# A change to a kernel

A Trainium2 kernel in raw Bass for eight cores. Each change is traced through the code before it is run; then its result is given, and at the end why.

## The inputs

From the reference program:

~~~python
kernel_name = 'mk_prb_d1_jaxref_2048_7d9f79'
def setup_inputs(seed: int = 0):
    np.random.seed(seed)
    _w = jnp.asarray
    def _L0_attn_setup():
        import jax, jax.numpy as jnp
        import numpy as np
        C = 8.0
        B, S, D = (4, 4096, 2048)
        key = jax.random.key(seed)
        k1, k2, k3, k4 = jax.random.split(key, 4)
        x = jax.random.normal(k1, (B, S, D), dtype=jnp.float32)
        std = 1.0 / np.sqrt(D)
        Wa = jax.random.normal(k2, (D, D), dtype=jnp.float32) * std
        Wx = jax.random.normal(k3, (D, D), dtype=jnp.float32) * std
        ba = jnp.zeros((D,), dtype=jnp.float32)
        bx = jnp.zeros((D,), dtype=jnp.float32)
        u = jax.random.uniform(k4, (D,), minval=0.9, maxval=0.999, dtype=jnp.float32)
        Lam = -jnp.log(u ** (-1.0 / C) - 1.0)
        return {'x': x, 'Wa': Wa, 'Wx': Wx, 'ba': ba, 'bx': bx, 'Lam': Lam}
    _L0_attn_in = _L0_attn_setup()
    def _L0_ffn_setup():
        import jax, jax.numpy as jnp
        import numpy as np
        RANK = 64
        SCALING = 1.0 / RANK
        TEMPERATURE = 1.0
        key = jax.random.key(seed)
        k_x, k_a, k_b, k_w = jax.random.split(key, 4)
        B_, S, D = (4, 2048, 2048)
        E, R, O = (8, RANK, 2048)
        x = jax.random.normal(k_x, (B_, S, D), dtype=jnp.float32)
        A = jax.random.normal(k_a, (E, R, D), dtype=jnp.float32) * (1.0 / np.sqrt(D))
        Bw = jax.random.normal(k_b, (E, O, R), dtype=jnp.float32) * 0.02
        Wr = jax.random.normal(k_w, (E, D), dtype=jnp.float32) * (1.0 / np.sqrt(D))
        br = jnp.zeros((E,), dtype=jnp.float32)
        return {'x': x, 'A': A, 'B': Bw, 'Wr': Wr, 'br': br}
    _L0_ffn_in = _L0_ffn_setup()
    _d = {
        "L0_attn_x": _L0_attn_in["x"],
        "L0_attn_Wa": _L0_attn_in["Wa"],
        "L0_attn_Wx": _L0_attn_in["Wx"],
        "L0_attn_ba": _L0_attn_in["ba"],
        "L0_attn_bx": _L0_attn_in["bx"],
        "L0_attn_Lam": _L0_attn_in["Lam"],
        "L0_ffn_A": _L0_ffn_in["A"],
        "L0_ffn_B": _L0_ffn_in["B"],
        "L0_ffn_Wr": _L0_ffn_in["Wr"],
        "L0_ffn_br": _L0_ffn_in["br"],
    }
    _x0 = _d["L0_attn_x"]
    _d["L0_attn_x"] = jax.random.normal(jax.random.fold_in(jax.random.key(seed), 1), (8, 2048, 2048), dtype=_x0.dtype)
    del _x0
    return _d
~~~

## The kernel

This version passes the check below. Parts that the changes do not touch are left out, as marked.

~~~python
import numpy as np
from contextlib import ExitStack
import concourse.bass as bass
import concourse.mybir as mybir
from concourse.bass_utils import run_bass_kernel_spmd
F32 = mybir.dt.float32
BF16 = mybir.dt.bfloat16
F16 = mybir.dt.float16
AF = mybir.ActivationFunctionType
ALU = mybir.AluOpType
AX = mybir.AxisListType.X
S = 2048
D = 2048
EPS = 1e-5
XS = 128.0
class Sem:
    def __init__(self, handle, name, marks, known):
        self.h = handle
        self.n = 0
        self.known = known
        self.at = marks.setdefault(name, {})
    def up(self, *key, by=1):
        self.n += by
        self.at[key] = self.n
        return self.h
    def __getitem__(self, key):
        key = key if isinstance(key, tuple) else (key,)
        return self, self.at[key] if self.known else self.at.get(key, 0)
class Eng:
    def __init__(self, e):
        self.e = e
        self.met = {}
    def wait_ge(self, *marks):
        for sem, v in marks:
            if self.met.get(id(sem), 0) < v:
                self.met[id(sem)] = v
                self.e.wait_ge(sem.h, v)
UNITS = 16
NR = 4
LA = 3
EU = (-2, -1)
XCOMBO = {"P1": 0, "P6": 1, "P7": 2, "P4": 3, "P2": 4, "P5": 5, "P3": 6}
SOURCE = {"P1": "A11", "P2": "A12", "P6": "S2", "P5": "S1", "P7": "S3",
          "P3": "S4", "P4": "A22"}
XD, WB, YB0 = 16, 6, 7
MADE = {"T1": (5, (("B12", 1), (0, -1))), "T3": (2, ((6, 1), ("B12", -1))),
        "T2": (1, ((2, 1), (0, 1))), "X3": (3, ((4, 1), (1, -1)))}
def items():
    out = [(0, u, n) for n in ("P1", "P2") for u in EU]
    for c in range(2):
        out += [(c, u, n) for n in ("P6", "P5", "P7", "P3", "P4") for u in EU]
        out += [(c, 0, "P1"), (c, 0, "P2")]
        for u in range(UNITS):
            y, last = u % 2 == 1, u == UNITS - 1
            out.append((c, u, "P6"))
            out += [(c, u, "H0")] if y else []
            out.append((c, u, "P5"))
            out += [(c, u, "H1")] if y else []
            out.append((c, u, "P7"))
            out += [(c, u, "H2")] if y else []
            out += [] if last else [(c, u + 1, "P1")]
            out += [(c, u, "H3")] if y else []
            out.append((c, u, "P3"))
            out += [(1, -2, "P1")] if last and c == 0 else []
            out.append((c, u, "P4"))
            if not last:
                out.append((c, u + 1, "P2"))
            elif c == 0:
                out += [(1, -2, "P2"), (1, -1, "P1"), (1, -1, "P2")]
    return out
ITEMS = items()
NP = len(ITEMS)
AT = {it: q for q, it in enumerate(ITEMS)}
# ... lines 74 to 92 left out
ROLE = roles()
GATED = [(0, 0), (0, 1), (1, 0), (1, 1), (0, 2), (0, 3), (1, 2), (1, 3)]
SPLITS = ((0, (0, 4)), (3, (6,)), (0, (5, 3)), (2, (2, 1)))
def extras():
    before, after = {}, {}
    def put(where, q, *step):
        where.setdefault(q, []).append(step)
    for c in range(2):
        put(before, AT[c, -1, "P7"], "router", c, 0)
        put(before, AT[c, -1, "P3"], "gates", c, 0)
        put(before, AT[c, -2, "P4"], "router", c, 1)
        q = AT[c, 0, "P1"]
        put(before, q, "gates", c, 1)
        for n in range(8):
            put(after, q + n - 1, "rows", c, n)
            put(before, q + n, "gated", c, n)
        for hp in range(8):
            put(after, AT[c, 2 * hp, "P6"], "bt load", c, hp)
    q = AT[0, 1, "P1"]
    for n in range(32):
        put(before, q + n * 6 // 7, "later load", n)
        put(after, q + n * 6 // 7 + 1, "later sum", n)
    put(after, q + 28, "roots")
    for hh, q in ((0, q + 29), (1, q + 79)):
        put(after, q, "diagonals", hh)
        put(before, q + 1, "spread", hh, 0)
        put(before, q + 2, "spread", hh, 1)
        put(before, q + 3, "land", 8 * hh)
        for kt in range(8):
            r, s = q + 5 + 6 * kt, 8 * hh + kt
            for k in range(4):
                put(after, r + k, "build", s, k)
            put(before, r + 2, "keep", s, 0)
            put(before, r + 2, "keep", s, 1)
            put(before, r + 4, "keep", s, 2)
            put(before, r + 4, "keep", s, 3)
            if kt < 7:
                put(before, r + 4, "land", s + 1)
    last = UNITS - 1
    for name, parts in (("P1", ((0, 0),)), ("P2", ((4, 0),)), ("P6", ((1, 0), (1, 1))),
                        ("P5", ((5, 0),)), ("H1", ((0, 1), (5, 1))), ("P7", ((2, 0), (2, 1))),
                        ("H2", ((4, 1),)), ("P3", ((6, 0), (6, 1))), ("P4", ((3, 0), (3, 1)))):
        for j, h in parts:
            put(after, AT[0, last, name] + 1, "reload", j, h)
    return before, after
def plan():
    steps = []
    add = steps.append
    before, after = extras()
    def item(q, combine=True, prep=True):
        if combine:
            add(("combine", q + LA + 1))
        steps.extend(before.get(q, ()))
        add(("product", q))
        if prep:
            add(("prep", q + LA))
        steps.extend(after.get(q, ()))
        add(("post", q))
    add(("constants",))
    for tb in range(2):
        for n in range(XD):
            add(("x load", tb, n))
    for name in ("A11", "A12"):
        for u in EU:
            add(("load", 0, u, name))
    for u in EU:
        for name in ("A21", "A22"):
            add(("load", 0, u, name))
    add(("mean", 0))
    for n in range(XD):
        add(("centre", 0, n))
    add(("scale", 0))
    add(("mean", 1))
    for kt in range(8):
        add(("norm", 0, kt))
    for n in range(XD):
        add(("centre", 1, n))
    add(("prep", 0))
    for kt in range(8, 16):
        add(("norm", 0, kt))
    add(("prep", 1))
    add(("scale", 1))
    add(("norm", 1, 0))
    add(("norm", 1, 8))
    item(0, False, False)
    add(("prep", 2))
    item(1, False, False)
    for kt in range(9):
        if kt < 7:
            add(("norm", 1, kt + 1))
            add(("norm", 1, kt + 9))
        for name, k in (("T1", kt), ("T2", kt - 1), ("T3", kt), ("X3", kt - 1)):
            if 0 <= k < 8:
                add(("made", name, k))
        if kt == 2:
            add(("prep", 3))
        if kt == 4:
            add(("combine", 4))
        if kt == 6:
            add(("combine", 5))
            add(("prep", 4))
    item(2, False)
    for q in range(3, NP):
        item(q)
    return steps
def program(marks, known):
    nc = bass.Bass("TRN2", target_bir_lowering=False)
    def din(name, shape, dt=F32):
        return nc.dram_tensor(name, shape, dt, kind="ExternalInput").ap()
    xin = din("x", [S, D])
    xT = din("xT", [D, S])
    wu = din("wu", [18, 4, 128, 1024])
# ... lines 205 to 213 left out
    out = nc.dram_tensor("out", [D, S], F32, kind="ExternalOutput").ap()
    hgd = nc.dram_tensor("hgd", [2, 4, 128, 2048], BF16, kind="Internal").ap()
    xd = nc.dram_tensor("xd", [7, 128, 8, 2, 512], F16, kind="Internal").ap()
    top = ExitStack()
    def sem(name):
        return Sem(top.enter_context(nc.semaphore(name)), name, marks, known)
    def sb(name, shape, dt=F32):
        return top.enter_context(nc.sbuf_tensor(name, shape, dt))
    ident = sb("identf", [128, 128])
    ones = sb("onesf", [128, 128])
# ... lines 224 to 249 left out
    ring = [sb(f"ring{j}", [128, 2048], BF16) for j in range(NR)]
# ... lines 251 to 255 left out
    bank = [top.enter_context(nc.psum_tensor(f"pb{j}", [128, 512], F32))
            for j in range(8)]
    cst_in = sem("cst_in")
# ... lines 259 to 261 left out
    x_in = [[sem(f"x_in{tb}_{n}") for n in range(16)] for tb in range(2)]
# ... lines 263 to 271 left out
    pe_stat, pe_made, pe_spread, pe_gate, pe_prod, pe_y = (
        sem(n) for n in ("pe_stat", "pe_made", "pe_spread", "pe_gate", "pe_prod", "pe_y"))
    act_x, act_g, act_w, act_r = (sem(n) for n in ("act_x", "act_g", "act_w", "act_r"))
    pool_x, pool_g, pool_w = (sem(n) for n in ("pool_x", "pool_g", "pool_w"))
    dve_s, dve_x, dve_g, dve_w, dve_r = (
        sem(n) for n in ("dve_s", "dve_x", "dve_g", "dve_w", "dve_r"))
    steps = plan()
    def ks(kt):
        return slice(kt * 128, kt * 128 + 128)
    def tcols(c, tb):
        return slice(c * 1024 + tb * 512, c * 1024 + tb * 512 + 512)
    def half(t, j):
        return t[:, j * 512:j * 512 + 512]
    def xc(j, kt, lo=False):
        o = kt * 1024 + (512 if lo else 0)
        return xs[j][:, o:o + 512]
    def x32(j, kt):
        return xs[j][:, kt * 1024:kt * 1024 + 1024].bitcast(F32)
    def source(tb, n):
        return ch[n][:] if tb else x32(1 if n < 8 else 3, n % 8)
    wb = [w[:] for w in wf] + [aux[:], btb[:].bitcast(F32)]
    auxh = [half(aux, o) for o in range(2)]
    T = [half(pa, i) for i in range(5)]
    BMT = T[0]
    DIAG = [[pa[:, 512 + 512 * w + 128 * i:640 + 512 * w + 128 * i] for i in range(4)]
            for w in range(2)]
    LT = [pa[:, 512 + 256 * i:768 + 256 * i] for i in range(4)]
    PAIR = [pa[:, 1536 + 512 * i:2048 + 512 * i].bitcast(F16).rearrange(
        "p (s w n) -> p s w n", s=2, w=2) for i in range(2)]
    sign16 = T[4].bitcast(BF16)
    SIGN = {1: sign16[:, 256:384], -1: sign16[:, 384:512]}
    MB, VB, TMPB = (4, 6), (5, 7), (4, 6, 5)
    RB, GB = (4, 5), (6, 7)
    C_, SCB, YB = 3, 2, (4, 5, 6, 7)
    S1B, S2B, XSB = ch[0], ch[1], ch[13]
    AB, IB, SB = [ch[j] for j in (2, 3, 4, 5)], [ch[j] for j in (6, 6, 7, 8)], ch[9:13]
    HT = {(0, 0): T[0], (1, 0): T[1], (0, 1): T[2], (1, 1): T[3], (2, 1): ch[6][:],
          (3, 1): ch[7][:], (2, 0): ch[8][:], (3, 0): ch[9][:]}
    LG, GX = (ch[10], ch[11]), (ch[12], ch[13])
    SG = [ch[14][:].bitcast(BF16), ch[15][:].bitcast(BF16)]
    def rt(c, hp, blk):
        j = blk if c or hp == 7 else blk % 2
        return (ch[14][:], ch[15][:], T[3], T[4])[j], rt_in[j]
    def rt_before(c, hp, blk):
        if hp == 0 and c == 0:
            return gating_done(0)
        if hp == 0:
            return gating_done(1)
        if c == 0 and hp == 7 and blk >= 2:
            return kept(15)
        return (dve_r["out", c, hp - 1, blk if c else 2 + blk % 2],)
    def wr_view(o):
        return bass.AP(wrhl, o, [[512, 128], [32, 16], [1, 8]])
    wr_src = bass.AP(pa, 4 * 512, [[2816, 128], [8, 16], [1, 8]])
    def tiles(first, step, n=2):
        return bass.AP(pa, 512 + 256 * first, [[2816, 128], [256 * step, n], [1, 256]])
    all_tiles = bass.AP(pa, 512, [[2816, 128], [512, 2], [256, 2], [1, 256]])
    all_means = bass.AP(pa, 0, [[2816, 128], [256, 2], [0, 2], [1, 256]])
    all_scales = bass.AP(bank[SCB], 0, [[512, 128], [256, 2], [0, 2], [1, 256]])
    def split_source(m):
        first, slots = SPLITS[m]
        return tiles(first, 1, len(slots))
    def split_into(m, w):
        return PAIR[m % 2][:, 0:len(SPLITS[m][1]), w, :]
    def kept(s):
        return [pair_out[m % 2][n][s, m] for m in (2, 3) for n in range(2)]
    def g4(t):
        return bass.AP(t, 0, [[32, 128], [8, 4], [1, 8]])
    def g4b(t):
        return bass.AP(t, 0, [[4, 128], [1, 4], [0, 8]])
    def g4s(t, o):
        return bass.AP(t, o, [[32, 128], [8, 4]])
    def hilo(q):
        r = ring[q % NR]
        return r[:, 0:1024], r[:, 1024:2048]
    def split_of(c, j, kt):
        if c:
            return (slot_in[j][kt // 4][j],)
        return act_x["hi", j, kt], (pool_x if j in (0, 4, 6, "B12") else dve_x)["lo", j, kt]
    def weight_of(q):
        return act_w["hi", q], pool_w["lo", q]
    def used(q):
        return (pe_y if ITEMS[q][2][0] == "H" else pe_prod)[q]
    def gating_done(c):
        return (act_g["hi", c, 7], pool_g["lo", c, 7], hg_out[0][c, 6], hg_out[1][c, 7],
                pe_gate["rows", c, 7], dve_g["gated", c, 7])
    def before(c, hp):
        return (c, hp - 1) if hp else (c - 1, 7)
    def weight_source(c, u, name):
        src = SOURCE[name]
        if src[0] == "A":
            again = u < 0 and src == "A22"
            return (wb_in[ROLE[c, u][src]]["again" if again else src, c, u],)
        return (dve_w[src, c, u],)
    NAME = {j: name for name, j in XCOMBO.items()}
    def sync_program(sync):
        q = Eng(sync)
        def load(c, u, name, key=None):
            r = ROLE[c, u][name]
            blk = ("A11", "A12", "A21", "A22").index(name)
            sync.dma_start(wb[r], wu[u + 2, blk]).then_inc(
                wb_in[r].up(key or name, c, u, by=16), 16)
        def residual(c, hp, blk):
            t, t_in = rt(c, hp, blk)
            sync.dma_start(t, xT[ks(hp + 8 * (blk // 2)), tcols(c, blk % 2)]).then_inc(
                t_in.up(c, hp, blk, by=16), 16)
        def store(c, hp, blk):
            q.wait_ge(dve_r["out", c, hp, blk])
            sync.dma_start(out[ks(hp + 8 * (blk // 2)), tcols(c, blk % 2)],
                           SB[blk][:]).then_inc(y_out[blk].up(c, hp, by=16), 16)
        def prep(i):
            if i >= NP:
                return
            c, u, name = ITEMS[i]
            n, s, last = u + 1, i % NR, u == UNITS - 1
            if name[0] == "H":
                kb = int(name[1])
                q.wait_ge(used(i - NR), *[hg_out[m % 2][c, m] for m in range(8)
                                          if GATED[m][1] == kb])
                sync.dma_start(ring[s][:], hgd[c, kb]).then_inc(hg_in[s].up(i, by=16), 16)
            elif u < 0:
                if name == "P5":
                    q.wait_ge(*weight_of(i))
                    load(c, u, "A22", "again")
                elif name == "P7":
                    q.wait_ge(*weight_of(i))
                    load(c, 0, "A21" if n == 0 else "A12")
                elif name == "P3" and n < 0:
                    q.wait_ge(*weight_of(i))
                    load(c, 0, "A22")
                elif name == "P3":
                    q.wait_ge(*weight_of(AT[c, -1, "P6"]), dve_w["S4", c, -1])
                    load(c, 0, "A11")
            elif last and c == 1:
# ... lines 406 to 409 left out
            elif name == "P5":
                q.wait_ge(*weight_of(i))
                load(1, -2, "A12") if last else load(c, n, "A11")
            elif name == "P7":
                q.wait_ge(dve_w["S3", c, u], dve_w["S2", c, u], *weight_of(AT[c, u, "P1"]))
                load(1, -1, "A11") if last else load(c, n, "A12")
                q.wait_ge(*weight_of(i))
                load(1, -1, "A12") if last else load(c, n, "A21")
            elif name == "P3":
                q.wait_ge(dve_w["S4", c, u], *weight_of(AT[c, u, "P6"]))
                load(1, -2, "A21") if last else load(c, n, "A22")
                if last:
                    q.wait_ge(*weight_of(i))
                    load(1, -2, "A22")
            elif name == "P4" and last:
                q.wait_ge(*weight_of(i))
                load(1, -1, "A21")
        def post(i):
            c, u, name = ITEMS[i]
            hp, last = u // 2, u == UNITS - 1
# ... lines 430 to 523 left out
    def tensor_program(tensor):
# ... lines 525 to 541 left out
        def y(i):
# ... lines 543 to 546 left out
            for o in range(2):
# ... lines 548 to 550 left out
                for tb in range(2):
# ... lines 552 to 562 left out
                    if kb == 3:
                        mm.then_inc(pe_y.up("y", c, hp, blk), 1)
            if kb == 3:
                pe_y.at[i,] = pe_y.n
            else:
                mm.then_inc(pe_y.up(i), 1)
        def bank_before(c, u, name):
            if name == "P6":
# ... lines 571 to 587 left out
            return dve_r["add", c, u - 1, "P3"] if name == "P2" else dve_r["add", c, u, "P2"]
        def product(i):
            c, u, name = ITEMS[i]
            if name[0] == "H":
# ... lines 592 to 599 left out
            j = XCOMBO[name]
            q.wait_ge(*weight_of(i))
            free = bank_before(c, u, name)
            if free:
                q.wait_ge(free)
            for kt in range(8):
                q.wait_ge(*split_of(c, j, kt))
                for n, (w, lo_x) in enumerate(((hi, False), (hi, True), (lo, False))):
                    mm = tensor.matmul(bank[b][:], w[:, ks(kt)], xc(j, kt, lo_x),
                                       start=(start and kt == 0 and n == 0),
                                       stop=(stop and kt == 7 and n == 2),
                                       skip_group_check=True)
            mm.then_inc(pe_prod.up(i), 1)
        made, earlier_made = 0, {}
        for step in steps:
            k, a = step[0], step[1:]
            if k == "mean":
                tb = a[0]
                q.wait_ge(cst_in["ones"])
                for n in range(XD):
                    q.wait_ge(x_in[tb][n]["x"])
                    mm = tensor.matmul(bank[MB[tb]][:], ones[:], source(tb, n), start=(n == 0),
                                       stop=(n == XD - 1), skip_group_check=True)
                mm.then_inc(pe_stat.up("mean", tb), 1)
            elif k == "centre":
                tb, n = a
                q.wait_ge(act_x["square", tb, n])
                tensor.matmul(bank[VB[tb]][:], ones[:], T[n % 4], start=(n == 0),
                              stop=(n == XD - 1), skip_group_check=True).then_inc(
                    pe_stat.up("square", tb, n), 1)
            elif k == "made":
                name, kt = a
                b = TMPB[made % 3]
                if made < 3:
                    q.wait_ge((dve_x["centred", 0, 15], dve_x["centred", 1, 15],
                               dve_x["norm", 0, 15])[made], dve_x["signs"])
                else:
                    q.wait_ge(*earlier_made[made % 3])
                j, terms = MADE[name]
                for n, (src, sign) in enumerate(terms):
                    q.wait_ge(*split_of(0, src, kt))
                    s = 1 if src == "B12" else src
                    for lo in (False, True):
                        mm = tensor.matmul(bank[b][:], SIGN[sign], xc(s, kt, lo),
                                           start=(n == 0 and not lo),
                                           stop=(n == len(terms) - 1 and lo),
                                           skip_group_check=True)
                mm.then_inc(pe_made.up(name, kt), 1)
                earlier_made[made % 3] = split_of(0, j, kt)
                made += 1
            elif k == "spread":
                hh, w = a
                q.wait_ge(dve_x["diagonals", hh], cst_in["ones"])
                if w:
                    q.wait_ge(act_x["spread", hh])
                else:
                    q.wait_ge(dve_x["n", 7] if hh else dve_r["add", 0, -2, "P3"])
                for i in range(4):
                    mm = tensor.matmul(bank[SCB][:, ks(i)], ones[:], DIAG[w][i],
                                       start=True, stop=True, skip_group_check=True)
                mm.then_inc(pe_spread.up(hh, w), 1)
            elif k == "router":
                router(*a)
            elif k == "gates":
# ... lines 664 to 667 left out
                for j in range(4):
                    mm = tensor.matmul(bank[GB[tb]][:, j * 8:j * 8 + 8], LG[tb][:, ks(j)],
                                       selr[:], start=True, stop=True, skip_group_check=True)
                mm.then_inc(pe_gate.up("logits", c, tb), 1)
            elif k == "gated":
                c, n = a
                q.wait_ge(dve_g["rows", c, n])
                q.wait_ge(dve_g["gated", c, n - 2] if n > 1 else dve_g["lt", c, n])
                for j in range(4):
                    mm = tensor.matmul(bank[GB[n % 2]][:, ks(j)], GX[n % 2][:, ks(j)], ident[:],
                                       start=True, stop=True, skip_group_check=True)
                mm.then_inc(pe_gate.up("rows", c, n), 1)
            elif k == "product":
                product(*a)
    def scalar_program(scalar):
        q = Eng(scalar)
        def split(j, kt, src):
            scalar.activation(xc(1 if j == "B12" else j, kt), src, AF.Copy).then_inc(
                act_x.up("hi", j, kt), 1)
        def sig(c, u, blk, src, bias, ht):
            dst = (IB if u % 2 else AB)[blk]
            scalar.activation(dst[:], src, AF.Sigmoid, bias=bias[:, ht:ht + 1],
                              scale=1.0 / XS).then_inc(act_r.up("sig", c, u, blk), 1)
        def copy(i):
            c, u, name = ITEMS[i]
            q.wait_ge(pe_prod[i])
            if u < 0:
# ... lines 695 to 702 left out
                elif name == "P4":
                    q.wait_ge(*split_of(0, 3, 7))
            else:
                dst, v, last = {"P1": (S1B, u - 1, "P7"), "P6": (S2B, u - 1, "P3"),
# ... lines 707 to 710 left out
                elif c:
                    q.wait_ge(dve_r["add", 0, 15, last])
            scalar.activation(dst, bank[u % 2][:], AF.Copy).then_inc(
                act_r.up("copy", c, u, name), 1)
        def post(i):
            c, u, name = ITEMS[i]
            if name in ("P1", "P6", "P7") or (u < 0 and name == "P4"):
# ... lines 718 to 749 left out
            if not isx and name in ("P5", "P3"):
# ... lines 751 to 754 left out
                else:
                    q.wait_ge(*weight_of(AT[c, -1, "P4"]))
                scalar.activation(btb[:, o * 1024:o * 1024 + 512], auxh[o], AF.Copy).then_inc(
                    act_w.up("bt", c, hp, o), 1)
            if name == "P4":
# ... lines 760 to 771 left out
        def pair(s, m):
            q.wait_ge(dve_x[("n", s) if m < 2 else ("X3", s)])
            if m > 1:
                q.wait_ge(*[pair_out[m % 2][n][s, m - 2] for n in range(len(SPLITS[m - 2][1]))])
            elif s:
                q.wait_ge(*[pair_out[m][n][s - 1, m + 2] for n in range(2)])
            scalar.activation(split_into(m, 0), split_source(m), AF.Copy).then_inc(
                act_x.up("pair", s, m), 1)
        made = 0
        for step in steps:
            k, a = step[0], step[1:]
            if k == "constants":
# ... lines 784 to 789 left out
                q.wait_ge(act_x["e"])
                scalar.activation(lam[:], cng[:], AF.Ln, bias=1.0).then_inc(act_x.up("ln"), 1)
                q.wait_ge(act_x["ln"])
                scalar.activation(cng[:], lam[:], AF.Copy, scale=-8.0).then_inc(
                    act_x.up("decay"), 1)
                q.wait_ge(wr_in["wr"], dve_x["router zero"])
                scalar.activation(wr_view(0), wr_src, AF.Copy).then_inc(act_x.up("router"), 1)
            elif k == "centre":
                tb, n = a
                q.wait_ge(dve_x["centred", tb, n])
                if n >= 4:
                    q.wait_ge(pe_stat["square", tb, n - 4])
                elif tb:
                    q.wait_ge(pe_stat["square", 0, 12 + n])
                scalar.activation(T[n % 4], source(tb, n), AF.Square).then_inc(
                    act_x.up("square", tb, n), 1)
            elif k == "scale":
                tb = a[0]
                q.wait_ge(pe_stat["square", tb, XD - 1], dve_x["eps"])
                scalar.activation(bank[VB[tb]][:], bank[VB[tb]][:], AF.Sqrt,
                                  bias=epsb[:, 1:2], scale=1.0 / XS ** 2).then_inc(
                    act_x.up("root", tb), 1)
            elif k == "norm":
                tb, n = a
                q.wait_ge(dve_x["norm", tb, n])
                kt = n % 8
                if tb == 1 and n < 8:
                    q.wait_ge(*split_of(0, 0, kt))
                split((0 if n < 8 else 4) if tb == 0 else ("B12" if n < 8 else 6), kt,
                      source(tb, n))
            elif k == "made":
                name, kt = a
                j = MADE[name][0]
                q.wait_ge(pe_made[name, kt])
                if name == "X3":
                    q.wait_ge(*split_of(0, 4, kt))
                split(j, kt, bank[TMPB[made % 3]][:])
                made += 1
            elif k == "roots":
# ... lines 829 to 833 left out
            elif k == "spread":
                hh, w = a
                if w == 0:
                    q.wait_ge(pe_spread[hh, 0])
                    if hh:
                        q.wait_ge(dve_x["n", 7])
                    scalar.activation(BMT, bank[SCB][:], AF.Copy).then_inc(
                        act_x.up("spread", hh), 1)
            elif k == "build":
# ... lines 843 to 849 left out
            elif k == "router":
# ... lines 851 to 854 left out
                else:
                    q.wait_ge(*split_of(0, 3, 7))
                scalar.activation(LG[tb][:], bank[RB[tb]][:], AF.Copy).then_inc(
                    act_g.up("logits", c, tb), 1)
            elif k == "gates":
# ... lines 860 to 890 left out
    def vector_program(vector):
        q = Eng(vector)
        def add(i):
            c, u, name = ITEMS[i]
            if u < 0:
                e = u + 2
                t = {"P2": T[e], "P7": ch[6 + e][:], "P3": T[2 + e]}[name]
                q.wait_ge(pe_prod[AT[c, u, "P5"] if name == "P7" else i],
                          act_r["copy", c, u, {"P2": "P1", "P7": "P7", "P3": "P6"}[name]])
                vector.tensor_tensor(t, t, bank[2 + e][:], ALU.add).then_inc(
                    dve_r.up("add", c, u, name), 1)
                return
            isx = u % 2
            s, b, blk = {"P2": (S1B, C_, 0), "P7": (S1B, C_, 3), "P3": (S2B, C_, 1)}[name]
            dst = (IB if isx else AB)[blk]
            hp = u // 2
            q.wait_ge(pe_prod[AT[c, u, "P5"] if name == "P7" else i],
                      act_r["copy", c, u, {"P2": "P1", "P7": "P7", "P3": "P6"}[name]])
            if isx and hp == 0:
                q.wait_ge(*gating_done(c))
            if isx and name == "P3":
                q.wait_ge(dve_r["scan", c, hp, 0])
            elif hp > 0 or c:
                q.wait_ge(dve_r["scan", *before(c, hp), 1 if isx and name == "P2" else blk])
            vector.tensor_tensor(dst[:], s[:], bank[b][:], ALU.add).then_inc(
                dve_r.up("add", c, u, name), 1)
# ... lines 917 to 961 left out
        def finish(c, hp, blk):
            sf = SB[blk]
            t, t_in = rt(c, hp, blk)
            q.wait_ge(pe_y["y", c, hp, blk], dve_r["scan", c, hp, blk | 1])
            if blk % 2 and c == 0:
                q.wait_ge(dve_r["carry", hp + 8 * (blk // 2)])
            vector.tensor_tensor(sf[:], sf[:], bank[YB[blk]][:], ALU.add).then_inc(
                dve_r.up("y", c, hp, blk), 1)
            q.wait_ge(dve_r["y", c, hp, blk], t_in[c, hp, blk])
            vector.tensor_tensor(sf[:], sf[:], t, ALU.add).then_inc(
                dve_r.up("out", c, hp, blk), 1)
        def post(i):
            c, u, name = ITEMS[i]
            hp, isx = u // 2, u % 2
# ... lines 976 to 1008 left out
        def combine(i):
            if i >= NP:
                return
            c, u, name = ITEMS[i]
            r = ROLE[c, u]
            a11, a12, a21, a22, s1, s2 = (
                wb[r[n]] for n in ("A11", "A12", "A21", "A22", "S1", "S2"))
            def s3():
                q.wait_ge(dve_w["S1", c, u], wb_in[r["A11"]]["A11", c, u])
                vector.tensor_tensor(a21, a11, a21, ALU.subtract).then_inc(
                    dve_w.up("S3", c, u), 1)
            if name == "P6":
                q.wait_ge(wb_in[r["A21"]]["A21", c, u], wb_in[r["A22"]]["A22", c, u])
                if u > 0:
                    q.wait_ge(*weight_of(AT[c, u - 1, "P3"]))
                elif u == 0:
                    q.wait_ge(*weight_of(AT[c, -1, "P3"]))
                vector.tensor_tensor(s1, a21, a22, ALU.add).then_inc(
                    dve_w.up("S1", c, u), 1)
                if u < 0:
                    s3()
                    q.wait_ge(dve_w["S3", c, u], *weight_of(AT[c, u, "P1"]))
                elif u > 0:
                    q.wait_ge(*weight_of(AT[c, u - 1, "P4"]))
                else:
                    q.wait_ge(*weight_of(AT[c, -2, "P4"]))
                q.wait_ge(dve_w["S1", c, u], wb_in[r["A11"]]["A11", c, u])
                vector.tensor_tensor(s2, s1, a11, ALU.subtract).then_inc(
                    dve_w.up("S2", c, u), 1)
            elif name == "P7" and u >= 0:
                s3()
            elif name == "P3":
                q.wait_ge(dve_w["S2", c, u], *weight_of(AT[c, u, "P2"]))
                vector.tensor_tensor(a12, a12, s2, ALU.subtract).then_inc(
                    dve_w.up("S4", c, u), 1)
        def build(s, kk):
            if kk == 0:
                hh = s // 8
                q.wait_ge(land_in[0]["land", s], land_in[1]["land", s], act_x["spread", hh])
                vector.tensor_tensor(all_tiles, all_tiles, all_means, ALU.subtract).then_inc(
                    dve_x.up("c", s), 1)
                q.wait_ge(dve_x["c", s], pe_spread[hh, 1])
                vector.tensor_tensor(all_tiles, all_tiles, all_scales, ALU.mult).then_inc(
                    dve_x.up("n", s), 1)
            elif kk == 2:
                q.wait_ge(dve_x["n", s], act_x["pair", s, 0], pool_x["pair", s, 0])
                vector.tensor_tensor(tiles(0, 2), tiles(2, 1), tiles(0, 2), ALU.subtract
                                     ).then_inc(dve_x.up("T1 T3", s), 1)
                q.wait_ge(dve_x["T1 T3", s], act_x["pair", s, 1], pool_x["pair", s, 1])
                vector.tensor_tensor(LT[3], LT[3], LT[0], ALU.subtract).then_inc(
                    dve_x.up("T2", s), 1)
                q.wait_ge(dve_x["T2", s])
                vector.tensor_tensor(LT[1], LT[1], LT[3], ALU.subtract).then_inc(
                    dve_x.up("X3", s), 1)
        def stats(tile, piece, src, *key):
            if piece == 0 and tile:
                q.wait_ge(dve_s["aggr", tile - 1])
            vector.bn_stats(st6[:, 6 * piece:6 * piece + 6], src).then_inc(dve_s.up(*key), 1)
            if piece == 3:
                q.wait_ge(dve_s[key])
                vector.bn_aggr(mv[:, 2 * tile:2 * tile + 2], st6[:]).then_inc(
                    dve_s.up("aggr", tile), 1)
        made = 0
        for step in steps:
            k, a = step[0], step[1:]
            if k == "constants":
# ... lines 1075 to 1077 left out
                q.wait_ge(id_in["ident"])
                vector.tensor_copy(SIGN[1], ident[:]).then_inc(dve_x.up("sign"), 1)
                vector.tensor_scalar(SIGN[-1], ident[:], -1.0, None, ALU.mult).then_inc(
                    dve_x.up("signs"), 1)
                q.wait_ge(wr_in["wr"], act_x["router"])
                vector.tensor_tensor(wr_view(8), wr_src, wr_view(0), ALU.subtract).then_inc(
                    dve_x.up("router"), 1)
            elif k == "centre":
                tb, n = a
                q.wait_ge(pe_stat["mean", tb])
                v = source(tb, n)
                vector.tensor_tensor(v, v, bank[MB[tb]][:], ALU.subtract).then_inc(
                    dve_x.up("centred", tb, n), 1)
            elif k == "scale":
                tb = a[0]
                q.wait_ge(act_x["root", tb])
                vector.reciprocal(bank[VB[tb]][:], bank[VB[tb]][:]).then_inc(
                    dve_x.up("scale", tb), 1)
            elif k == "norm":
                tb, n = a
                q.wait_ge(dve_x["scale", tb], act_x["square", tb, n])
                v = source(tb, n)
                vector.tensor_tensor(v, v, bank[VB[tb]][:], ALU.mult).then_inc(
                    dve_x.up("norm", tb, n), 1)
            elif k == "made":
                name, kt = a
                j = MADE[name][0]
                q.wait_ge(pe_made[name, kt], act_x["hi", j, kt])
                if name == "X3":
                    q.wait_ge(*split_of(0, 4, kt))
                vector.tensor_tensor(xc(j, kt, True), bank[TMPB[made % 3]][:], xc(j, kt),
                                     ALU.subtract).then_inc(dve_x.up("lo", j, kt), 1)
                made += 1
            elif k == "later sum":
# ... lines 1112 to 1114 left out
            elif k == "diagonals":
                hh = a[0]
                if hh:
                    q.wait_ge(*[done["pair", 7, m] for m in (2, 3) for done in (act_x, pool_x)])
                else:
                    q.wait_ge(act_x["sd", 1])
# ... lines 1121 to 1135 left out
            elif k == "rows":
# ... lines 1137 to 1144 left out
                else:
                    q.wait_ge(*split_of(0, 3, 7))
                vector.tensor_copy(GX[n % 2].rearrange("p (j e r) -> p j e r", j=4, e=2), gv
                                   ).then_inc(dve_g.up("rows", c, n), 1)
            elif k == "gated":
                c, n = a
                tb, kb = GATED[n]
                u, name = ((-2, "P2"), (-1, "P2"), (-2, "P3"), (-1, "P3"), (-2, "P4"), (-1, "P4"),
                           (-2, "P7"), (-1, "P7"))[n]
                q.wait_ge(act_r["copy", c, u, "P4"] if name == "P4" else dve_r["add", c, u, name])
                q.wait_ge(pe_gate["rows", c, n])
                vector.tensor_tensor(HT[kb, tb], HT[kb, tb], bank[GB[n % 2]][:], ALU.mult
# ... lines 1157 to 1161 left out
    def gates(vector, q, c, tb):
# ... lines 1163 to 1168 left out
        q.wait_ge(dve_g["mx", c, tb])
        vector.tensor_tensor(g4(g_ls), g4(g_lt), g4b(g_mx), ALU.subtract).then_inc(
            dve_g.up("ls", c, tb), 1)
        q.wait_ge(act_g["exp", c, tb])
# ... lines 1173 to 1195 left out
        q.wait_ge(dve_g["c", c, tb])
        vector.scalar_tensor_tensor(g_g[tb][:], g_pr[:], 1.0 / (64.0 * XS), g_c1[:], ALU.mult,
                                    ALU.mult).then_inc(dve_g.up("gates", c, tb), 1)
    def pool_program(pool):
        q = Eng(pool)
        def less(dst, src, hi, mark, *key_of):
            pool.tensor_tensor(dst, src, hi, ALU.subtract).then_inc(mark.up(*key_of), 1)
        for step in steps:
            k, a = step[0], step[1:]
            if k == "norm":
                tb, n = a
                kt = n % 8
                j = (0 if n < 8 else 4) if tb == 0 else ("B12" if n < 8 else 6)
                s = 1 if j == "B12" else j
                q.wait_ge(dve_x["norm", tb, n], act_x["hi", j, kt])
                less(xc(s, kt, True), source(tb, n), xc(s, kt), pool_x, "lo", j, kt)
            elif k == "build":
                s, kk = a
                for m in {1: (0, 1), 3: (2, 3)}.get(kk, ()):
                    q.wait_ge(act_x["pair", s, m])
                    less(split_into(m, 1), split_source(m), split_into(m, 0), pool_x,
                         "pair", s, m)
            elif k == "gated":
                c, n = a
                tb, kb = GATED[n]
                sg = SG[n % 2]
                q.wait_ge(act_g["hi", c, n])
                if n >= 2:
                    q.wait_ge(hg_out[n % 2][c, n - 2])
                less(half(sg, 1), HT[kb, tb], half(sg, 0), pool_g, "lo", c, n)
            elif k == "prep":
# ... lines 1227 to 1230 left out
                hi, lo = hilo(i)
                q.wait_ge(*weight_source(c, u, name), act_w["hi", i])
                if i >= NR:
                    q.wait_ge(used(i - NR))
# ... lines 1235 to 1244 left out
    with nc.Block("all") as blk:
        @blk.sync
        def _(sync):
            sync_program(sync)
        @blk.tensor
        def _(tensor):
            tensor_program(tensor)
        @blk.scalar
        def _(scalar):
            scalar_program(scalar)
        @blk.vector
        def _(vector):
            vector_program(vector)
        @blk.gpsimd
        def _(gpsimd):
            pool_program(gpsimd)
    top.close()
    return nc
def build_nc():
    marks = {}
    program(marks, False)
    return program(marks, True)
def _prep_shared(inputs):
# ... lines 1268 to 1270 left out
    A = np.asarray(inputs["L0_ffn_A"], f32)
    B = np.asarray(inputs["L0_ffn_B"], f32)
# ... lines 1273 to 1277 left out
    def tiles(W):
        v = W.reshape(2, -1, 128, 2, 8, 128)
        return v.transpose(1, 0, 3, 5, 4, 2).reshape(-1, 4, 128, 1024)
# ... lines 1281 to 1287 left out
    return {
# ... lines 1289 to 1295 left out
        "brb": np.ascontiguousarray(np.tile(br.reshape(1, 8), (128, 4))),
# ... lines 1297 to 1300 left out
def kernel(**inputs):
    x = np.asarray(inputs["L0_attn_x"], np.float32)
    shared = _prep_shared(inputs)
    nc = build_nc()
    in_maps = [dict(shared, x=np.ascontiguousarray(x[c]),
                    xT=np.ascontiguousarray(x[c].T)) for c in range(8)]
    res = run_bass_kernel_spmd(nc, in_maps, core_ids=list(range(8)))
    outp = np.empty((8, S, D), np.float32)
    for c, r in enumerate(res.results):
        outp[c] = np.asarray(r["out"]).T
    return outp
~~~

## The check

Each version is built for the chip and then run in the instruction-level simulator with its race detector on. The run must end, and the outputs must be finite and agree with the reference within bounds. A version can fail by a data race, a semaphore race, a deadlock, NaN or inf, wrong values, a read of memory that it has not written, or a refusal by the build. The simulator fills memory that was never written with NaN and refuses most reads of bytes that still belong to an earlier tile.

## Change 1, to the kernel above

~~~diff
--- before.py
+++ after.py
@@ -43,12 +43,12 @@
 SOURCE = {"P1": "A11", "P2": "A12", "P6": "S2", "P5": "S1", "P7": "S3",
           "P3": "S4", "P4": "A22"}
 XD, WB, YB0 = 16, 6, 7
-MADE = {"T1": (5, (("B12", 1), (0, -1))), "T3": (2, ((6, 1), ("B12", -1))),
-        "T2": (1, ((2, 1), (0, 1))), "X3": (3, ((4, 1), (1, -1)))}
+EORD = (("P5", "P6", "P7", "P3", "P4"), ("P6", "P5", "P7", "P3", "P4"))
+MADE = {"T3": (2, 1, 0), "X3": (3, 4, 1)}
 def items():
     out = [(0, u, n) for n in ("P1", "P2") for u in EU]
     for c in range(2):
-        out += [(c, u, n) for n in ("P6", "P5", "P7", "P3", "P4") for u in EU]
+        out += [(c, u, n) for n in EORD[c] for u in EU]
         out += [(c, 0, "P1"), (c, 0, "P2")]
         for u in range(UNITS):
             y, last = u % 2 == 1, u == UNITS - 1
@@ -139,13 +139,11 @@
     steps = []
     add = steps.append
     before, after = extras()
-    def item(q, combine=True, prep=True):
-        if combine:
-            add(("combine", q + LA + 1))
+    def item(q):
+        add(("combine", q + LA + 1))
         steps.extend(before.get(q, ()))
         add(("product", q))
-        if prep:
-            add(("prep", q + LA))
+        add(("prep", q + LA))
         steps.extend(after.get(q, ()))
         add(("post", q))
     add(("constants",))
@@ -158,41 +156,67 @@
     for u in EU:
         for name in ("A21", "A22"):
             add(("load", 0, u, name))
-    add(("mean", 0))
+    for n in range(XD):
+        add(("mean", 0, n))
+    add(("mean out", 0))
     for n in range(XD):
         add(("centre", 0, n))
+        add(("mean", 1, n))
+    add(("mean out", 1))
     add(("scale", 0))
-    add(("mean", 1))
+    add(("prep", 0))
     for kt in range(8):
         add(("norm", 0, kt))
+        add(("split", 0, kt))
     for n in range(XD):
         add(("centre", 1, n))
-    add(("prep", 0))
-    for kt in range(8, 16):
-        add(("norm", 0, kt))
+    add(("product", 0))
     add(("prep", 1))
+    add(("product", 1))
+    for kt in range(8):
+        add(("norm", 0, kt + 8))
+        add(("split", 4, kt))
     add(("scale", 1))
-    add(("norm", 1, 0))
-    add(("norm", 1, 8))
-    item(0, False, False)
     add(("prep", 2))
-    item(1, False, False)
-    for kt in range(9):
-        if kt < 7:
-            add(("norm", 1, kt + 1))
-            add(("norm", 1, kt + 9))
-        for name, k in (("T1", kt), ("T2", kt - 1), ("T3", kt), ("X3", kt - 1)):
-            if 0 <= k < 8:
-                add(("made", name, k))
-        if kt == 2:
+    add(("product", 2))
+    for kt in range(8):
+        add(("norm", 1, kt))
+        add(("T1", kt))
+        add(("split", 5, kt))
+        if kt == 3:
+            add(("combine", 4))
             add(("prep", 3))
-        if kt == 4:
-            add(("combine", 4))
-        if kt == 6:
+            add(("post", 0))
+        if kt == 5:
             add(("combine", 5))
             add(("prep", 4))
-    item(2, False)
-    for q in range(3, NP):
+            add(("post", 1))
+    add(("product", 3))
+    add(("post", 2))
+    add(("product", 4))
+    for kt in range(8):
+        add(("norm", 1, kt + 8))
+        add(("T2", kt))
+        add(("split", 1, kt))
+        if kt == 2:
+            add(("prep", 5))
+            add(("post", 3))
+        if kt == 4:
+            add(("combine", 6))
+            add(("prep", 6))
+    add(("product", 5))
+    add(("post", 4))
+    add(("combine", 7))
+    for kt in range(8):
+        add(("made", "T3", kt))
+        add(("made", "X3", kt))
+        add(("split", 6, kt))
+        if kt == 1:
+            add(("prep", 7))
+        if kt == 4:
+            add(("prep", 8))
+    add(("post", 5))
+    for q in range(6, NP):
         item(q)
     return steps
 def program(marks, known):
@@ -301,6 +325,7 @@
     sign16 = T[4].bitcast(BF16)
     SIGN = {1: sign16[:, 256:384], -1: sign16[:, 384:512]}
     MB, VB, TMPB = (4, 6), (5, 7), (4, 6, 5)
+    MEAN = [half(ring[3][:].bitcast(F32), tb) for tb in range(2)]
     RB, GB = (4, 5), (6, 7)
     C_, SCB, YB = 3, 2, (4, 5, 6, 7)
     S1B, S2B, XSB = ch[0], ch[1], ch[13]
@@ -347,7 +372,14 @@
     def split_of(c, j, kt):
         if c:
             return (slot_in[j][kt // 4][j],)
-        return act_x["hi", j, kt], (pool_x if j in (0, 4, 6, "B12") else dve_x)["lo", j, kt]
+        return act_x["hi", j, kt], (dve_x if j in (2, 3) else pool_x)["lo", j, kt]
+    def centred(tb, n):
+        return (pool_x if n % 3 == 2 else dve_x)["centred", tb, n]
+    def split_tile(j, kt):
+        return {0: (source(0, kt), dve_x["norm", 0, kt]),
+                4: (source(0, kt + 8), dve_x["norm", 0, kt + 8]),
+                6: (source(1, kt + 8), dve_x["norm", 1, kt + 8]),
+                5: (source(1, kt), dve_x["T1", kt]), 1: (source(1, kt), dve_x["T2", kt])}[j]
     def weight_of(q):
         return act_w["hi", q], pool_w["lo", q]
     def used(q):
@@ -391,7 +423,7 @@
                 sync.dma_start(ring[s][:], hgd[c, kb]).then_inc(hg_in[s].up(i, by=16), 16)
             elif u < 0:
                 if name == "P5":
-                    q.wait_ge(*weight_of(i))
+                    q.wait_ge(*weight_of(i), dve_w["S2", c, u])
                     load(c, u, "A22", "again")
                 elif name == "P7":
                     q.wait_ge(*weight_of(i))
@@ -614,13 +646,12 @@
         for step in steps:
             k, a = step[0], step[1:]
             if k == "mean":
-                tb = a[0]
-                q.wait_ge(cst_in["ones"])
-                for n in range(XD):
-                    q.wait_ge(x_in[tb][n]["x"])
-                    mm = tensor.matmul(bank[MB[tb]][:], ones[:], source(tb, n), start=(n == 0),
-                                       stop=(n == XD - 1), skip_group_check=True)
-                mm.then_inc(pe_stat.up("mean", tb), 1)
+                tb, n = a
+                q.wait_ge(cst_in["ones"], x_in[tb][n]["x"])
+                mm = tensor.matmul(bank[MB[tb]][:], ones[:], source(tb, n), start=(n == 0),
+                                   stop=(n == XD - 1), skip_group_check=True)
+                if n == XD - 1:
+                    mm.then_inc(pe_stat.up("mean", tb), 1)
             elif k == "centre":
                 tb, n = a
                 q.wait_ge(act_x["square", tb, n])
@@ -631,19 +662,16 @@
                 name, kt = a
                 b = TMPB[made % 3]
                 if made < 3:
-                    q.wait_ge((dve_x["centred", 0, 15], dve_x["centred", 1, 15],
-                               dve_x["norm", 0, 15])[made], dve_x["signs"])
+                    q.wait_ge(dve_x["norm", 1, 15], dve_x["signs"])
                 else:
                     q.wait_ge(*earlier_made[made % 3])
-                j, terms = MADE[name]
-                for n, (src, sign) in enumerate(terms):
+                j, plus, minus = MADE[name]
+                for src, sign in ((plus, 1), (minus, -1)):
                     q.wait_ge(*split_of(0, src, kt))
-                    s = 1 if src == "B12" else src
                     for lo in (False, True):
-                        mm = tensor.matmul(bank[b][:], SIGN[sign], xc(s, kt, lo),
-                                           start=(n == 0 and not lo),
-                                           stop=(n == len(terms) - 1 and lo),
-                                           skip_group_check=True)
+                        mm = tensor.matmul(bank[b][:], SIGN[sign], xc(src, kt, lo),
+                                           start=(sign == 1 and not lo),
+                                           stop=(sign == -1 and lo), skip_group_check=True)
                 mm.then_inc(pe_made.up(name, kt), 1)
                 earlier_made[made % 3] = split_of(0, j, kt)
                 made += 1
@@ -682,7 +710,7 @@
     def scalar_program(scalar):
         q = Eng(scalar)
         def split(j, kt, src):
-            scalar.activation(xc(1 if j == "B12" else j, kt), src, AF.Copy).then_inc(
+            scalar.activation(xc(j, kt), src, AF.Copy).then_inc(
                 act_x.up("hi", j, kt), 1)
         def sig(c, u, blk, src, bias, ht):
             dst = (IB if u % 2 else AB)[blk]
@@ -796,7 +824,7 @@
                 scalar.activation(wr_view(0), wr_src, AF.Copy).then_inc(act_x.up("router"), 1)
             elif k == "centre":
                 tb, n = a
-                q.wait_ge(dve_x["centred", tb, n])
+                q.wait_ge(centred(tb, n))
                 if n >= 4:
                     q.wait_ge(pe_stat["square", tb, n - 4])
                 elif tb:
@@ -809,14 +837,18 @@
                 scalar.activation(bank[VB[tb]][:], bank[VB[tb]][:], AF.Sqrt,
                                   bias=epsb[:, 1:2], scale=1.0 / XS ** 2).then_inc(
                     act_x.up("root", tb), 1)
-            elif k == "norm":
-                tb, n = a
-                q.wait_ge(dve_x["norm", tb, n])
-                kt = n % 8
-                if tb == 1 and n < 8:
+            elif k == "mean out":
+                tb = a[0]
+                q.wait_ge(pe_stat["mean", tb])
+                scalar.activation(MEAN[tb], bank[MB[tb]][:], AF.Copy).then_inc(
+                    act_x.up("mean", tb), 1)
+            elif k == "split":
+                j, kt = a
+                src, mark = split_tile(j, kt)
+                q.wait_ge(mark)
+                if j == 1:
                     q.wait_ge(*split_of(0, 0, kt))
-                split((0 if n < 8 else 4) if tb == 0 else ("B12" if n < 8 else 6), kt,
-                      source(tb, n))
+                split(j, kt, src)
             elif k == "made":
                 name, kt = a
                 j = MADE[name][0]
@@ -1017,7 +1049,7 @@
                 q.wait_ge(dve_w["S1", c, u], wb_in[r["A11"]]["A11", c, u])
                 vector.tensor_tensor(a21, a11, a21, ALU.subtract).then_inc(
                     dve_w.up("S3", c, u), 1)
-            if name == "P6":
+            if name == (EORD[c][0] if u < 0 else "P6"):
                 q.wait_ge(wb_in[r["A21"]]["A21", c, u], wb_in[r["A22"]]["A22", c, u])
                 if u > 0:
                     q.wait_ge(*weight_of(AT[c, u - 1, "P3"]))
@@ -1025,6 +1057,7 @@
                     q.wait_ge(*weight_of(AT[c, -1, "P3"]))
                 vector.tensor_tensor(s1, a21, a22, ALU.add).then_inc(
                     dve_w.up("S1", c, u), 1)
+            if name == "P6":
                 if u < 0:
                     s3()
                     q.wait_ge(dve_w["S3", c, u], *weight_of(AT[c, u, "P1"]))
@@ -1084,10 +1117,11 @@
                     dve_x.up("router"), 1)
             elif k == "centre":
                 tb, n = a
-                q.wait_ge(pe_stat["mean", tb])
-                v = source(tb, n)
-                vector.tensor_tensor(v, v, bank[MB[tb]][:], ALU.subtract).then_inc(
-                    dve_x.up("centred", tb, n), 1)
+                if n % 3 != 2:
+                    q.wait_ge(act_x["mean", tb])
+                    v = source(tb, n)
+                    vector.tensor_tensor(v, v, bank[MB[tb]][:], ALU.subtract).then_inc(
+                        dve_x.up("centred", tb, n), 1)
             elif k == "scale":
                 tb = a[0]
                 q.wait_ge(act_x["root", tb])
@@ -1099,6 +1133,16 @@
                 v = source(tb, n)
                 vector.tensor_tensor(v, v, bank[VB[tb]][:], ALU.mult).then_inc(
                     dve_x.up("norm", tb, n), 1)
+            elif k == "T1":
+                kt = a[0]
+                q.wait_ge(dve_x["norm", 1, kt], dve_x["norm", 0, kt])
+                vector.tensor_tensor(source(1, kt), source(1, kt), source(0, kt), ALU.subtract
+                                     ).then_inc(dve_x.up("T1", kt), 1)
+            elif k == "T2":
+                kt = a[0]
+                q.wait_ge(dve_x["norm", 1, kt + 8], *split_of(0, 5, kt))
+                vector.tensor_tensor(source(1, kt), source(1, kt + 8), source(1, kt), ALU.subtract
+                                     ).then_inc(dve_x.up("T2", kt), 1)
             elif k == "made":
                 name, kt = a
                 j = MADE[name][0]
@@ -1202,13 +1246,18 @@
             pool.tensor_tensor(dst, src, hi, ALU.subtract).then_inc(mark.up(*key_of), 1)
         for step in steps:
             k, a = step[0], step[1:]
-            if k == "norm":
-                tb, n = a
-                kt = n % 8
-                j = (0 if n < 8 else 4) if tb == 0 else ("B12" if n < 8 else 6)
-                s = 1 if j == "B12" else j
-                q.wait_ge(dve_x["norm", tb, n], act_x["hi", j, kt])
-                less(xc(s, kt, True), source(tb, n), xc(s, kt), pool_x, "lo", j, kt)
+            if k == "mean out":
+                tb = a[0]
+                q.wait_ge(act_x["mean", tb])
+                for n in range(2, XD, 3):
+                    v = source(tb, n)
+                    less(v, v, MEAN[tb], pool_x, "centred", tb, n)
+            elif k == "split":
+                j, kt = a
+                q.wait_ge(act_x["hi", j, kt])
+                if j == 1:
+                    q.wait_ge(*split_of(0, 0, kt))
+                less(xc(j, kt, True), split_tile(j, kt)[0], xc(j, kt), pool_x, "lo", j, kt)
             elif k == "build":
                 s, kk = a
                 for m in {1: (0, 1), 3: (2, 3)}.get(kk, ()):
~~~

### Trace

1. Hunks in order.
 - `EORD` swaps P5 and P6 for c=0. `MADE` keeps T3 (slot 2 = slot 1 − slot 0) and X3 (3 = 4 − 1).
 - `plan` is rewritten for items 0–5.
 - `MEAN` places two fp32 halves in `ring[3]`. `split_of`, `centred` and `split_tile` are new or altered.
 - Sync P5 gains `dve_w["S2", c, u]`.
 - PE: mean per n, and a new `made` form. ACT: "mean out" and "split".
 - DVE: S1 moves to the first edge item, centring drops n%3==2, and T1 and T2 become vector subtractions in `ch`. Pool: centring plus the low parts of slots 0, 4, 5, 1, 6.

2. Algebra. T1 = B12 − B11 from `source(1,kt) - source(0,kt)`, and T2 = B22 − T1 from `source(1,kt+8) - source(1,kt)`. T3 = T2 − B11 = B22 − B12, and X3 = B21 − T2. The old table gave T2 = T3 + B11, the same value.

3. Plan coverage. c=0 items: 0–3 P1,P1,P2,P2; 4,5 P5; 6,7 P6; 8,9 P7; 10,11 P3; 12,13 P4; 14 (0,0,P1).
 - Products 0–5 are explicit, preps 0–8, posts 0–5. `item(6)` continues with product 6, prep 9, post 6.
 - Combines 4–7 are explicit and `item(6)` gives 10. Combines 8 and 9 would be P7 with u<0, which does nothing.
 - The lowest q in `extras` is AT[0,-1,"P7"]=9, so no before/after step is lost.

4. Means and centring. Bank 4 and 6 are means, 5 and 7 variances. During centre 0, PE writes 5 (squares) and 6 (mean 1), while DVE reads 4 after `act_x["mean", 0]`. The two accumulation groups lie in different banks, so they meet the Trainium skill's PSUM page's rule that two groups open at once in the same bank × quadrant cannot both use `first_mm`.
 - Pool takes n=2,5,8,11,14 with `MEAN` in SBUF, so it never touches PSUM. ACT's square waits on `centred(tb, n)`, choosing the right engine's mark, and DVE's norm waits on that square.
 - Cycle? PE centre(0,n) needs ACT square, which needs centring, which needs mean 0 only. ACT "mean out 1" follows the squares and needs mean(1,15), which PE issues after centre(0,15). No cycle.

5. `ring[3]` as MEAN: 2048 bf16 = 4096 bytes = 2×512 fp32, so it fits. Prep 3 has i<NR and hence no `used` wait. Does ACT overwrite a mean still being read? Before prep 3 ACT has passed every `q.wait_ge(centred(tb, n))` through (1,15), covering Pool's reads of `MEAN`. Pool's low half follows `act_w["hi", 3]`.

6. Splits and `xs` reuse. Slot 1 tile kt overlays `source(0,kt)`. ACT waits on `dve_x["T2",kt]` (past T1's read in the dve_x count) and `split_of(0,0,kt)`; Pool waits on the latter as well. T2 overwrites `source(1,kt)` only after `split_of(0,5,kt)`, both reads. X3 overlays `source(0,kt+8)`; ACT and DVE both wait on `split_of(0,4,kt)`. Pool marks cover 0,4,5,1,6 and DVE marks 2,3, as `split_of` says.

7. Weights. S1 for u=-2 comes at combine 4, with A21 and A22 awaited. S3 and S2 come at combine 6, with S1, A11, S3 and `weight_of(0)` awaited. Reloading A22 in prep 4 could overwrite S1 before S2 reads it if the two share a slot; `roles` is left out, but the new `dve_w["S2", c, u]` closes that. Sync then sits until combine 6, and DVE does not need sync for it: all first loads were issued. For c=1, EORD[1][0] is "P6", so the order is the old one.

8. Progress by hand.
 - Product 4 waits on add(-2,P2): post 2, after product 3, needs product 2 and the copy from post 0. Both precede.
 - Product 5 needs prep 5 and post 3, both at T2 kt=2; post 3 needs product 3, earlier on PE.
 - Prep 8 at made kt=4 needs used(4), and product 4 precedes `made` on PE.
 - Copies to T[0],T[1] at posts 0,1 wait on pe_prod, which PE raises after its square matmuls. Matmuls complete in program order per the Trainium skill's TensorE page.

9. `made` banks. The first three (banks 4, 6, 5) wait on `dve_x["norm", 1, 15]`, past all bank 4–7 readers. There are 16 uses: T3_7 is index 14 on bank 5, X3_7 index 15 on bank 4, X3_6 index 13 on bank 6. Formerly index 31, X3_7, was on bank 6 and bank 4 ended with T2_7.
 - This matters: the router for tb=0 writes RB[0]=4 before product 9. Product 8 gives T3_7, and its weight gives Pool past split(6,4), but nothing printed before it makes PE wait for DVE's low read of X3_7 in bank 4.
 - `router` is left out, so whether it waits on `split_of(0,3,7)` cannot be settled. The ACT copy of its logits does wait on that mark.

10. `ch` reuse. T3 and X3 no longer imply slot 6's low parts, so is ch[8..15] still protected?
 - P4's copies into ch[8], ch[9] follow product 12, hence product 10, which waits on `split_of(0,6,kt)` for all kt.
 - LG[0]=ch[10] is written after the router, behind product 8 on PE; `weight_of(8)` has Pool's prep 8 after split(6,4), so the kt=2 read is past. GpSimd's queue is FIFO per core and the completion increment joins all cores.
 - LG[1]=ch[11] and GX=ch[12],ch[13] come after product 10 or later. P7's copy into ch[6+e] follows product 6, which awaits slot 1.

11. Legality. The new ops are SBUF subtractions, one PSUM operand at most on DVE, none on Pool; the ACT copy PSUM→SBUF is ordinary. The new marks are all raised under the names waited on.

12. Weighing. No printed fault survives. The riskiest new reuse that the print settles is `MEAN` in `ring[3]`, closed by ACT's `centred(tb, n)` waits. The open point is bank 4 between X3_7 and the router, resting on unseen lines; if it fails, a data race in PSUM would be met first. The forecast is a pass with that reservation.

Verdict before the run: it passes the check (chance of passing: 66 in 100).

### Result

The version deadlocked.

~~~text
DeadlockException: Deadlock detected!
simulate(): machine quiescent with 5 timeline(s) still parked — deadlock:
  Core 0: PE waits for ACT, ACT waits for DVE, DVE waits for PE.
  Core 0: PE is stuck at I-1499 (EventSemaphore, just before kernel.py:640): act_w (Sem192) is 5 and must be >= 6. ACT I-9599 (Activation, kernel.py:919) would add 1, but comes 13 instructions after I-9586, where ACT is stuck; 278 more instructions would add to it.
  Core 0: ACT is stuck at I-9586 (EventSemaphore, just before kernel.py:713): dve_x (Sem198) is 78 and must be >= 107. DVE I-11666 (TensorTensor, kernel.py:1152) would add 1, but comes 2 instructions after I-11664, where DVE is stuck; 112 more instructions would add to it.
  Core 0: DVE is stuck at I-11664 (EventSemaphore, just before kernel.py:1152): pe_made (Sem185) is 0 and must be >= 1. PE I-1532 (Matmult, kernel.py:672) would add 1, but comes 33 instructions after I-1499, where PE is stuck; 15 more instructions would add to it.
  Core 0: PL is stuck at I-14074 (EventSemaphore, just before kernel.py:1246): act_x (Sem190) is 64 and must be >= 65. ACT I-9589 (Activation, kernel.py:713) would add 1, but comes 3 instructions after I-9586, where ACT is stuck; 99 more instructions would add to it.
  Core 0: SP is stuck at I-90 (EventSemaphore, just before kernel.py:404): act_w (Sem192) is 5 and must be >= 6. ACT I-9599 (Activation, kernel.py:919) would add 1, but comes 13 instructions after I-9586, where ACT is stuck; 278 more instructions would add to it.
~~~

## Trying a fix

ACT's wait for dve_x >= 107 stands before the `scalar.activation` in `split`, while DVE has raised 78. The change records `dve_x.up("T2", kt)` for its eight new tiles, but `build` already records `dve_x.up("T2", s)` for s from 0 to 15. `Sem.at` keeps one number per key, so the second `program` pass hands `split_tile` the late value from `build`. DVE's 78 already include all T2 subtractions; it waits for pe_made >= 1, PE waits for act_w >= 6 (product 5), and ACT's prep 5 lies behind the wait. The new mark needs its own key; renaming it touches one writer and one reader. Trace step 9's open point is mended too: `TMPB` puts X3_7, index 15, in router bank 4. Order (6, 5, 4) puts it in bank 6 and T3_7, whose splits product 8 awaits, in bank 4.

~~~diff
--- before.py
+++ after.py
@@ -325,5 +325,5 @@
     sign16 = T[4].bitcast(BF16)
     SIGN = {1: sign16[:, 256:384], -1: sign16[:, 384:512]}
-    MB, VB, TMPB = (4, 6), (5, 7), (4, 6, 5)
+    MB, VB, TMPB = (4, 6), (5, 7), (6, 5, 4)
     MEAN = [half(ring[3][:].bitcast(F32), tb) for tb in range(2)]
     RB, GB = (4, 5), (6, 7)
@@ -380,5 +380,5 @@
                 4: (source(0, kt + 8), dve_x["norm", 0, kt + 8]),
                 6: (source(1, kt + 8), dve_x["norm", 1, kt + 8]),
-                5: (source(1, kt), dve_x["T1", kt]), 1: (source(1, kt), dve_x["T2", kt])}[j]
+                5: (source(1, kt), dve_x["T1", kt]), 1: (source(1, kt), dve_x["T2 tile", kt])}[j]
     def weight_of(q):
         return act_w["hi", q], pool_w["lo", q]
@@ -1143,5 +1143,5 @@
                 q.wait_ge(dve_x["norm", 1, kt + 8], *split_of(0, 5, kt))
                 vector.tensor_tensor(source(1, kt), source(1, kt + 8), source(1, kt), ALU.subtract
-                                     ).then_inc(dve_x.up("T2", kt), 1)
+                                     ).then_inc(dve_x.up("T2 tile", kt), 1)
             elif k == "made":
                 name, kt = a
~~~

With its own key, the slot 1 split waits for a count within the 78 that DVE has reached, so ACT reaches prep 5 and PE product 5. The bank order keeps the same three banks, whose first uses all wait on `dve_x["norm", 1, 15]`, and leaves the last uses in the banks they had before the change. Adding no increments leaves every count alone. The remaining risk is a race or weight slot conflict in left-out lines that the deadlock hid; a pass is likelier. Chance of passing: 82 in 100.

The patched version passed the check.

The run confirms that the separate key removes the deadlock; the patched version was not run on a chip. The rename cures the fault with no added wait and gives up nothing of the change. Renaming the mark in `build` would also do. The new `TMPB` does not leave every last use where it was before the change: X3_7 is in bank 6 and X3_6 in bank 5 as before, but bank 4 then ended with T2_7 and now ends with T3_7. The `TMPB` hunk was not tested alone, and its need is a guess at the left-out `router`: "is mended too" shows a precaution, not a proven race.

## Why change 1 failed

`up` stores `self.at[key] = self.n`, and `return program(marks, True)` starts from the marks of a complete first pass, so a wait emitted ahead of its increment reads the last value stored under its key. Before the change, `build` alone raised `"T2"` on `dve_x` in the printed lines. The wrong threshold is in the program, so a chip would hang too (not run); the Trainium skill's page on debugging hangs lists unsatisfiable semaphore waits as a cause.

The trace in hindsight. Step 6 went wrong at "ACT waits on `dve_x["T2",kt]` (past T1's read in the dve_x count)": it assumed that the key meant the new subtraction. Step 11 repeated this with "raised under the names waited on", checking that a writer existed but not that it was the only one.

Step 8 tested progress by hand but omitted ACT's first `split` of slot 1 before prep 5, where the cycle closes. Step 12's "No printed fault survives" is therefore false.

The possible bank 4 race in steps 9 and 12 was not in the report. The patched version moves X3_7 to another bank, so its pass does not settle whether the old order raced.

To carry over. When a change adds a named mark to a semaphore whose table keeps one value per key, search every `up` on that semaphore for the same key, including loops over a different index. Then compute which value the waiting engine reads.
